# Carry-factor subtraction moved from VectorE to ScalarE in the layer-0 chunk loop; node-phase arena reordered and the layer-1 accumulator's clearing and semaphore bases moved earlier

A Trainium2 kernel in raw Bass, reviewed for correctness before it was run.

## The reference

~~~python
import numpy as np
import jax
import jax.numpy as jnp
def _softmax(x, axis=-1):
    return jax.nn.softmax(x, axis=axis)
def _gelu(x):
    return jax.nn.gelu(x, approximate=True)
def _silu(x):
    return jax.nn.silu(x)
def _sigmoid(x):
    return jax.nn.sigmoid(x)
def _layernorm(x, axis=-1, eps=1e-05):
    m = jnp.mean(x, axis=axis, keepdims=True)
    v = jnp.var(x, axis=axis, keepdims=True)
    return (x - m) / jnp.sqrt(v + eps)
def _scatter_add(tgt, idx, src, axis=0):
    return tgt.at[idx].add(src)
def _segment_sum(src, seg, n):
    return jax.ops.segment_sum(src, seg, n)
kernel_name = 'mk_gnn_resnorm_d2_gnn_r8_be14cf'
def setup_inputs(seed: int=0):
    np.random.seed(seed)
    _w = jnp.asarray
    def _rec_inputs():
        import jax
        import jax.numpy as jnp
        _gk = jax.random.key(seed)
        x = -0.000202 + 1 * jax.random.normal(jax.random.fold_in(_gk, 1), (6250, 128), jnp.float32)
        src = jax.random.randint(jax.random.fold_in(_gk, 2), (100000,), 0, 6250, jnp.int32)
        dst = jax.random.randint(jax.random.fold_in(_gk, 3), (100000,), 0, 6250, jnp.int32)
        _o = jnp.argsort(dst, stable=True)
        src = src[_o]
        dst = dst[_o]
        edge_attr_16 = 0.000196303 + 1.00016 * jax.random.normal(jax.random.fold_in(_gk, 11), (100000, 16), jnp.float32)
        return (x, src, dst, edge_attr_16)
    x, src, dst, edge_attr_16 = _rec_inputs()
    def _L0_gnn_setup():
        import jax, jax.numpy as jnp
        import numpy as np
        N_NODES = 6250
        N_EDGES = 200000
        D = 128
        H = 8
        DH = D // H
        FF = 512
        EPS = 1e-05
        def _layer_norm(x, g, b):
            mu = jnp.mean(x, axis=-1, keepdims=True)
            var = jnp.mean(jnp.square(x - mu), axis=-1, keepdims=True)
            return (x - mu) * jax.lax.rsqrt(var + EPS) * g + b
        key = jax.random.key(seed)
        ks = jax.random.split(key, 12)
        s = 0.05
        X = jax.random.normal(ks[0], (N_NODES, D), dtype=jnp.float32)
        edge_index = jax.random.randint(ks[1], (2, N_EDGES), 0, N_NODES, dtype=jnp.int64)
        return {'X': X, 'edge_index': edge_index, 'Wq': jax.random.normal(ks[2], (D, D), dtype=jnp.float32) * s, 'Wk': jax.random.normal(ks[3], (D, D), dtype=jnp.float32) * s, 'Wv': jax.random.normal(ks[4], (D, D), dtype=jnp.float32) * s, 'W0': jax.random.normal(ks[5], (D, D), dtype=jnp.float32) * s, 'ln1_g': jnp.ones((D,), dtype=jnp.float32), 'ln1_b': jnp.zeros((D,), dtype=jnp.float32), 'fc1_w': jax.random.normal(ks[6], (D, FF), dtype=jnp.float32) * s, 'fc1_b': jnp.zeros((FF,), dtype=jnp.float32), 'fc2_w': jax.random.normal(ks[7], (FF, D), dtype=jnp.float32) * s, 'fc2_b': jnp.zeros((D,), dtype=jnp.float32), 'ln2_g': jnp.ones((D,), dtype=jnp.float32), 'ln2_b': jnp.zeros((D,), dtype=jnp.float32)}
    _L0_gnn_all = _L0_gnn_setup()
    _L0_gnn_in = {k: v for k, v in _L0_gnn_all.items() if k in ('Wq', 'Wk', 'Wv', 'W0', 'ln1_g', 'ln1_b', 'fc1_w', 'fc1_b', 'fc2_w', 'fc2_b', 'ln2_g', 'ln2_b')}
    del _L0_gnn_all
    def _L1_gnn_setup():
        import jax, jax.numpy as jnp
        import numpy as np
        N = 6250
        IN_DIM = 128
        OUT_DIM = 128
        EA_DIM = 16
        REQ_DIM = 16
        E_TOTAL = 200000
        def _directional_msg(x, src, dst, edge_attr, req, W1, b1, W2, b2, n_nodes):
            x_j = x[src]
            req_e = jnp.broadcast_to(req, (src.shape[0], req.shape[-1]))
            m = jnp.concatenate([x_j, edge_attr, req_e], axis=-1)
            h = jax.nn.relu(m @ W1 + b1) @ W2 + b2
            return jax.ops.segment_sum(h, dst, num_segments=n_nodes)
        key = jax.random.key(seed)
        ks = jax.random.split(key, 16)
        cat_dim = IN_DIM + EA_DIM + REQ_DIM
        s = 0.02
        return {'x': jax.random.normal(ks[0], (N, IN_DIM), dtype=jnp.float32), 'edge_index': jax.random.randint(ks[1], (2, E_TOTAL), 0, N, dtype=jnp.int32), 'edge_attr': jax.random.normal(ks[2], (E_TOTAL, EA_DIM), dtype=jnp.float32), 'req_emb': jax.random.normal(ks[3], (1, REQ_DIM), dtype=jnp.float32), 'W1f': jax.random.normal(ks[4], (cat_dim, OUT_DIM), dtype=jnp.float32) * s, 'b1f': jnp.zeros((OUT_DIM,), dtype=jnp.float32), 'W2f': jax.random.normal(ks[5], (OUT_DIM, OUT_DIM), dtype=jnp.float32) * s, 'b2f': jnp.zeros((OUT_DIM,), dtype=jnp.float32), 'W1b': jax.random.normal(ks[6], (cat_dim, OUT_DIM), dtype=jnp.float32) * s, 'b1b': jnp.zeros((OUT_DIM,), dtype=jnp.float32), 'W2b': jax.random.normal(ks[7], (OUT_DIM, OUT_DIM), dtype=jnp.float32) * s, 'b2b': jnp.zeros((OUT_DIM,), dtype=jnp.float32), 'Wu': jax.random.normal(ks[8], (OUT_DIM, OUT_DIM), dtype=jnp.float32) * s, 'bu': jnp.zeros((OUT_DIM,), dtype=jnp.float32), 'eps': jnp.zeros((1,), dtype=jnp.float32)}
    _L1_gnn_all = _L1_gnn_setup()
    _L1_gnn_in = {k: v for k, v in _L1_gnn_all.items() if k in ('req_emb', 'W1f', 'b1f', 'W2f', 'b2f', 'W1b', 'b1b', 'W2b', 'b2b', 'Wu', 'bu', 'eps')}
    del _L1_gnn_all
    return {'x': x, 'src': src, 'dst': dst, 'edge_attr_16': edge_attr_16, 'L0_gnn_Wq': _L0_gnn_in['Wq'], 'L0_gnn_Wk': _L0_gnn_in['Wk'], 'L0_gnn_Wv': _L0_gnn_in['Wv'], 'L0_gnn_W0': _L0_gnn_in['W0'], 'L0_gnn_ln1_g': _L0_gnn_in['ln1_g'], 'L0_gnn_ln1_b': _L0_gnn_in['ln1_b'], 'L0_gnn_fc1_w': _L0_gnn_in['fc1_w'], 'L0_gnn_fc1_b': _L0_gnn_in['fc1_b'], 'L0_gnn_fc2_w': _L0_gnn_in['fc2_w'], 'L0_gnn_fc2_b': _L0_gnn_in['fc2_b'], 'L0_gnn_ln2_g': _L0_gnn_in['ln2_g'], 'L0_gnn_ln2_b': _L0_gnn_in['ln2_b'], 'L1_gnn_req_emb': _L1_gnn_in['req_emb'], 'L1_gnn_W1f': _L1_gnn_in['W1f'], 'L1_gnn_b1f': _L1_gnn_in['b1f'], 'L1_gnn_W2f': _L1_gnn_in['W2f'], 'L1_gnn_b2f': _L1_gnn_in['b2f'], 'L1_gnn_W1b': _L1_gnn_in['W1b'], 'L1_gnn_b1b': _L1_gnn_in['b1b'], 'L1_gnn_W2b': _L1_gnn_in['W2b'], 'L1_gnn_b2b': _L1_gnn_in['b2b'], 'L1_gnn_Wu': _L1_gnn_in['Wu'], 'L1_gnn_bu': _L1_gnn_in['bu'], 'L1_gnn_eps': _L1_gnn_in['eps']}
def reference(x, src, dst, edge_attr_16, L0_gnn_Wq, L0_gnn_Wk, L0_gnn_Wv, L0_gnn_W0, L0_gnn_ln1_g, L0_gnn_ln1_b, L0_gnn_fc1_w, L0_gnn_fc1_b, L0_gnn_fc2_w, L0_gnn_fc2_b, L0_gnn_ln2_g, L0_gnn_ln2_b, L1_gnn_req_emb, L1_gnn_W1f, L1_gnn_b1f, L1_gnn_W2f, L1_gnn_b2f, L1_gnn_W1b, L1_gnn_b1b, L1_gnn_W2b, L1_gnn_b2b, L1_gnn_Wu, L1_gnn_bu, L1_gnn_eps):
    import jax
    import jax.numpy as jnp
    def _L0_gnn_ref(X, edge_index, Wq, Wk, Wv, W0, ln1_g, ln1_b, fc1_w, fc1_b, fc2_w, fc2_b, ln2_g, ln2_b):
        import jax, jax.numpy as jnp
        import numpy as np
        N_NODES = 6250
        N_EDGES = 200000
        D = 128
        H = 8
        DH = D // H
        FF = 512
        EPS = 1e-05
        def _layer_norm(x, g, b):
            mu = jnp.mean(x, axis=-1, keepdims=True)
            var = jnp.mean(jnp.square(x - mu), axis=-1, keepdims=True)
            return (x - mu) * jax.lax.rsqrt(var + EPS) * g + b
        N = X.shape[0]
        src = edge_index[0]
        dst = edge_index[1]
        q = (X @ Wq).reshape(N, H, DH)
        k = (X @ Wk).reshape(N, H, DH)
        v = (X @ Wv).reshape(N, H, DH)
        scores = jnp.einsum('ehd,ehd->eh', q[dst], k[src]) / jnp.sqrt(jnp.float32(DH))
        m = jax.ops.segment_max(scores, dst, num_segments=N)
        ex = jnp.exp(scores - m[dst])
        denom = jax.ops.segment_sum(ex, dst, num_segments=N)
        alpha = ex / (denom[dst] + 1e-09)
        agg = jax.ops.segment_sum(alpha[:, :, None] * v[src], dst, num_segments=N)
        embedding = agg.reshape(N, D) @ W0
        h1 = _layer_norm(X + embedding, ln1_g, ln1_b)
        ff = jax.nn.relu(h1 @ fc1_w + fc1_b) @ fc2_w + fc2_b
        return _layer_norm(h1 + ff, ln2_g, ln2_b)
    def _L1_gnn_ref(x, edge_index, edge_attr, req_emb, W1f, b1f, W2f, b2f, W1b, b1b, W2b, b2b, Wu, bu, eps):
        import jax, jax.numpy as jnp
        import numpy as np
        N = 6250
        IN_DIM = 128
        OUT_DIM = 128
        EA_DIM = 16
        REQ_DIM = 16
        E_TOTAL = 200000
        def _directional_msg(x, src, dst, edge_attr, req, W1, b1, W2, b2, n_nodes):
            x_j = x[src]
            req_e = jnp.broadcast_to(req, (src.shape[0], req.shape[-1]))
            m = jnp.concatenate([x_j, edge_attr, req_e], axis=-1)
            h = jax.nn.relu(m @ W1 + b1) @ W2 + b2
            return jax.ops.segment_sum(h, dst, num_segments=n_nodes)
        n_nodes = x.shape[0]
        E = edge_index.shape[1] // 2
        req = req_emb.reshape(1, -1)
        x_self = x
        src_f, dst_f = (edge_index[0, :E], edge_index[1, :E])
        src_b, dst_b = (edge_index[0, E:], edge_index[1, E:])
        h_in = _directional_msg(x, src_f, dst_f, edge_attr[:E], req, W1f, b1f, W2f, b2f, n_nodes)
        h_out = _directional_msg(x, src_b, dst_b, edge_attr[E:], req, W1b, b1b, W2b, b2b, n_nodes)
        h = (1.0 + eps) * x_self + h_in + h_out
        return jax.nn.relu(h @ Wu + bu)
    edge_index = jnp.stack([src, dst])
    x = _layernorm(x + _L0_gnn_ref(x, edge_index, L0_gnn_Wq, L0_gnn_Wk, L0_gnn_Wv, L0_gnn_W0, L0_gnn_ln1_g, L0_gnn_ln1_b, L0_gnn_fc1_w, L0_gnn_fc1_b, L0_gnn_fc2_w, L0_gnn_fc2_b, L0_gnn_ln2_g, L0_gnn_ln2_b), axis=-1)
    x = _layernorm(x + _L1_gnn_ref(x, edge_index, edge_attr_16, L1_gnn_req_emb, L1_gnn_W1f, L1_gnn_b1f, L1_gnn_W2f, L1_gnn_b2f, L1_gnn_W1b, L1_gnn_b1b, L1_gnn_W2b, L1_gnn_b2b, L1_gnn_Wu, L1_gnn_bu, L1_gnn_eps), axis=-1)
    return x
_drawn_inputs = setup_inputs
def setup_inputs(seed=0):
    import zlib
    import numpy as np
    out = dict(_drawn_inputs(seed))
    spreads = {'L0_gnn_ln1_g': (1.0, 0.2),
     'L0_gnn_ln1_b': (0.0, 0.1),
     'L0_gnn_fc1_b': (0.0, 0.1),
     'L0_gnn_fc2_b': (0.0, 0.1),
     'L0_gnn_ln2_g': (1.0, 0.2),
     'L0_gnn_ln2_b': (0.0, 0.1),
     'L1_gnn_b1f': (0.0, 0.286),
     'L1_gnn_b2f': (0.0, 0.1),
     'L1_gnn_b1b': (0.0, 0.434),
     'L1_gnn_b2b': (0.0, 0.1),
     'L1_gnn_bu': (0.0, 0.1)}
    factors = {'edge_attr_16': 7.416, 'L0_gnn_Wq': 4.043, 'L0_gnn_Wk': 4.015}
    for name, (base, spread) in spreads.items():
        noise = np.random.default_rng([zlib.crc32(name.encode()), seed]).standard_normal(out[name].shape)
        drawn = base * np.exp(spread * noise) if base else spread * noise
        out[name] = jnp.asarray(drawn.astype(out[name].dtype))
    for name, factor in factors.items():
        out[name] = (out[name] * factor).astype(out[name].dtype)
    return out
~~~

## The kernel before

This version passed the check below.

Parts that the change does not touch are left out, as marked.

~~~python
from contextlib import ExitStack
import concourse.bass as bass
from concourse import mybir
F32 = mybir.dt.float32
BF16 = mybir.dt.bfloat16
I32 = mybir.dt.int32
ALU = mybir.AluOpType
ACT = mybir.ActivationFunctionType
AX_X = mybir.AxisListType.X
ds = bass.ds
P = 128
N = 6250
D = 128
E = 100000
H = 8
DH = D // H
FF = 512
FC = FF // P
EA = 16
HALF = E // 2
EPS = 1e-5
BIG = 1e30
NT = 125
TILES = N // NT
GRP = 5
GROUPS = TILES // GRP
assert TILES * NT == N and GROUPS * GRP == TILES
G = 4
CH = G * P
VT = 2 * TILES
BASE1 = -(-(HALF + CH) // CH) * CH
END1 = BASE1 + HALF
CP = 32
AW = DH + 1
RW = H * AW
LW = D + 1
U = 6
LAG = 4
TR, TC = 88, 3
TE = TR * TC
ITERS = -(-((E + (CH - 1) * (TILES + 1)) // CH + LAG) // U)
assert ITERS * U + LAG <= TE
MAGIC = 1.5 * 2 ** 23
BASE = 8
EP, EQ = 125, 400
def gnn_kernel(nc, x, src, dst, ea, wq, wk, wv, w0, ln1g, ln1b, fc1w, fc1b, fc2w, fc2b, ln2g, ln2b,
               req, w1f, b1f, w2f, b2f, w1b, b1b, w2b, b2b, wu, bu, eps, out):
    with ExitStack() as ctx:
        def dram(name, shape, dt):
            return nc.dram_tensor(name, shape, dt, kind="Internal").ap()
        def sb(name, shape, dt=F32):
            return ctx.enter_context(nc.sbuf_tensor(name, shape, dt))
        def sem(name):
            return ctx.enter_context(nc.semaphore(name))
# ... lines 55 to 99 left out
        ARENA = 38000
        arena = sb("arena", [P, ARENA])
        top = [0]
        def carve(n, start=None):
            if start is not None:
                top[0] = start
            a = arena[:, top[0]:top[0] + n]
            top[0] += n
            assert top[0] <= ARENA, top[0]
            return a
        PENW = CH + 8
        acc0 = carve((TILES + 1) * RW, 0)
        qsp = carve(TILES * 3 * D // 2).bitcast(BF16)
        zero0 = top[0]
        contrib = carve(2 * (H + G * RW))
        prod = carve(2 * CH)
# ... lines 116 to 123 left out
        kv = carve(U * kvw)
        zero1 = top[0]
        st = carve(U * CH // 2).bitcast(BF16)
        drow = carve(3 * CH)
# ... lines 128 to 136 left out
        xcp = carve(GRP * D)
        assert top[0] <= zero1 + U * CH // 2
        srci = carve(2 * EQ, 0).bitcast(I32)
        srcb = carve(EQ).bitcast(I32)
# ... lines 141 to 144 left out
        dstm = carve(2 * EQ)
        fill = carve(2 * CH)
        filli = carve(CH).bitcast(I32)
        assert top[0] <= TILES * RW
        carve(0, zero1 + U * CH // 2 + 3 * CH + 2 * U * G + G + H + RW)
        cnt = carve(VT)
        kcol = carve(TC)
        iota_u = carve(64)
        thr = carve(TILES)
        seg = carve(VT)
        nch = carve(VT)
        nchi = carve(VT).bitcast(I32)
        cum = carve(VT)
        spos = carve(VT)
        hotv = carve(VT)
        col = carve(8 * TC)
        tbe = carve(16 * 2 + 12)
        av = carve(GRP * D, (TILES + 1) * RW)
        rden = carve(GRP * H)
        nTa = carve(GRP * P)
        nTh = carve(GRP * P)
        nTx = carve(GRP * P)
        res = carve(GRP * D)
        res2 = carve(GRP * D)
        h1 = carve(GRP * D)
        h1c = carve(2 * GRP * D)
        ffT = carve(FC * GRP * P)
        norm1 = [carve(n) for n in (GRP * 6, GRP * 2, GRP, GRP)]
        norm2 = [carve(n) for n in (GRP * 6, GRP * 2, GRP, GRP)]
        yst = carve(GRP * 2 * D)
        acc1 = carve((VT + 1) * LW, 0)
        late = max(top[0], (TILES + 1) * RW + 17000)
        con1 = carve(3 * G * LW, late)
        eaT = carve(2 * P)
        deg3 = carve(GRP * 3)
        yg = carve(U * G * D)
        s1 = carve(U * CH)
        hid = carve(2 * CH)
        eat = carve(U * P)
        dcol1 = carve(U * G)
        idx1 = carve(U * G).bitcast(I32)
        late_end = top[0]
        aT = carve(GRP * P * 3, late_end - (U * G * D + U * CH + 2 * CH + U * P + 2 * U * G))
        degT = carve(GRP * P)
        fin = carve(GRP * D)
        norm3 = [carve(n) for n in (GRP * 6, GRP * 2, GRP, GRP)]
        fout = carve(GRP * D)
        fx = carve(3 * GRP * D)
        ps = ctx.enter_context(nc.psum_tensor("ps", [P, 8 * 512], F32))
        def bank(b, n=1):
            return ps[:, b * 512:(b + n) * 512]
        s_zero = sem("s_zero"); s_const = sem("s_const"); s_pool = sem("s_pool")
        s_w = sem("s_w"); s_w2 = sem("s_w2"); s_blk = sem("s_blk"); s_x = sem("s_x"); s_dst = sem("s_dst")
        s_wmm = sem("s_wmm"); s_wcp = sem("s_wcp")
        s_xTp = sem("s_xTp"); s_xT = sem("s_xT"); s_q = sem("s_q"); s_kv = sem("s_kv")
        s_qs = sem("s_qs"); s_kvst = sem("s_kvst"); s_kvo = sem("s_kvo"); s_kvfree = sem("s_kvfree"); s_kz = sem("s_kz")
        s_pre = sem("s_pre"); s_dst_out = sem("s_dst_out"); s_prev = sem("s_prev"); s_pen = sem("s_pen")
        s_cnt = sem("s_cnt"); s_seg = sem("s_seg"); s_tab = sem("s_tab"); s_tabo = sem("s_tabo")
        s_tabi = sem("s_tabi"); s_arr = sem("s_arr"); s_ea = sem("s_ea"); s_eac = sem("s_eac"); s_dv = sem("s_dv")
        s_init = sem("s_init"); s_bank = sem("s_bank"); s_pj = sem("s_pj"); s_xcp = sem("s_xcp"); s_wu = sem("s_wu"); s_mark = sem("s_mark")
        l_ld = [sem(f"l_ld{k}") for k in range(U)]
        l_ix = [sem(f"l_ix{k}") for k in range(U)]
        l_g = [sem(f"l_g{k}") for k in range(U)]
        l_hot = sem("l_hot"); l_kq = sem("l_kq"); l_kt = sem("l_kt"); l_kc = sem("l_kc"); l_prod = sem("l_prod"); l_s = sem("l_s")
        l_scr = sem("l_scr"); l_f = sem("l_f"); l_c = sem("l_c"); l_d = sem("l_d"); l_e = sem("l_e")
        l_pv = sem("l_pv"); l_agg = sem("l_agg"); l_acc = sem("l_acc"); l_over = sem("l_over"); l_dcr = sem("l_dcr"); l_rsc = sem("l_rsc"); l_at = sem("l_at"); m_over = sem("m_over")
        n_a = sem("n_a"); n_aTp = sem("n_aTp"); n_aT = sem("n_aT"); n_emb = sem("n_emb")
        n_v = [sem(f"n_v{k}") for k in range(3)]
        n_s = [sem(f"n_s{k}") for k in range(3)]
        n_h1 = sem("n_h1"); n_hTp = sem("n_hTp")
        n_hT = sem("n_hT"); n_f1 = sem("n_f1"); n_f1s = sem("n_f1s"); n_f2 = sem("n_f2")
        n_h1c = sem("n_h1c"); n_x1 = sem("n_x1"); n_x1c = sem("n_x1c"); n_xTp = sem("n_xTp"); n_xT = sem("n_xT")
        n_y = sem("n_y"); n_ys = sem("n_ys"); n_yo = sem("n_yo"); n_yfree = sem("n_yfree")
        m_zero = sem("m_zero"); m_pool = sem("m_pool")
        m_ld = [sem(f"m_ld{k}") for k in range(U)]
        m_ix = [sem(f"m_ix{k}") for k in range(U)]
        m_g = [sem(f"m_g{k}") for k in range(U)]
        m_hot = sem("m_hot"); m_eTp = sem("m_eTp"); m_eT = sem("m_eT"); m_u = sem("m_u")
        m_hid = sem("m_hid"); m_con = sem("m_con"); m_agg = sem("m_agg"); m_acc = sem("m_acc")
        f_deg = sem("f_deg"); f_tp = sem("f_tp"); f_t = sem("f_t"); f_o = sem("f_o"); f_r = sem("f_r"); f_b = sem("f_b"); f_x = sem("f_x")
        f_var = sem("f_var"); f_sd = sem("f_sd"); f_out = sem("f_out"); f_dma = sem("f_dma"); f_free = sem("f_free")
        block = ctx.enter_context(nc.Block())
        dst_halves = dst.rearrange("(h p c) -> p h c", h=2, c=EQ)
        src_halves = src.rearrange("(h p c) -> p h c", h=2, c=EQ)
        v3 = lambda a, b: a.rearrange("p (b c) -> p b c", b=b)
        def bases(eng, *pairs):
            for s_, lag in pairs:
                eng.sem_inc(s_, BASE - lag)
        def counter(eng, name, start):
            c = eng.alloc_register(name)
            eng.reg_mov(c, start)
            return c
        def passes(eng, one_pass):
            one_pass(0, None)
            with eng.Fori(0, GROUPS - 1) as i:
                one_pass(i + 1, i)
            one_pass(None, GROUPS - 1)
        def passes3(eng, one_pass, between=None):
            one_pass(0, None, None)
            one_pass(1, 0, None)
            if between:
                between()
            with eng.Fori(0, GROUPS - 2) as i:
                one_pass(i + 2, i + 1, i)
            one_pass(None, GROUPS - 1, GROUPS - 2)
            one_pass(None, None, GROUPS - 1)
        def linker(eng, s_):
            made = eng.alloc_register("made")
            eng.reg_mov(made, 0)
            def link(ins, apart=False):
                ins.then_inc(s_, 1)
                eng.reg_add(made, made, 1)
                if apart:
                    eng.wait_ge(s_, 1)
                eng.wait_ge(s_, made)
            return link
        @block.sync
        def _(sp):
# ... lines 263 to 325 left out
            with sp.Fori(0, n0) as i:
                for u in range(U):
                    off = sp.value_load(tab_sb[0][0:1, ds(4 * (i * U + (u + LAG)), 1)], min_val=0, max_val=E)
                    off2 = sp.value_load(tab_sb[0][0:1, ds(4 * (i * U + (u + LAG - 2)), 1)], min_val=0, max_val=E)
                    sp.wait_ge(s_init, 3)
                    sp.wait_ge(l_pv, used)
                    sp.dma_start(v3(idx, U)[:, u, :], i0[ds(off, CH)].rearrange("(p g) -> p g", g=G)).then_inc(l_ix[u], 16)
                    sp.dma_start(v3(dcol, U)[:, u, :], d0[ds(off + 1, CH)].rearrange("(p g) -> p g", g=G)).then_inc(l_ld[u], 16)
# ... lines 334 to 342 left out
            with sp.Fori(0, GROUPS) as i:
                sp.wait_ge(n_ys, i + 2)
                for h in range(2):
                    sp.dma_start(y_tab[ds(h * N + i * (GRP * NT), GRP * NT), :].rearrange("(t p) d -> p t d", p=NT),
                                 v3(yst, GRP)[0:NT, :, h * D:(h + 1) * D]).then_inc(n_yo, 16)
                sp.wait_ge(n_yo, 32 * i + 32)
                sp.sem_inc(n_yfree, 1)
            sp.wait_ge(m_pool, 5)
# ... lines 351 to 355 left out
            with sp.Fori(0, n1) as i:
                for u in range(U):
                    off = sp.value_load(tab_sb[1][0:1, ds(4 * (i * U + (u + LAG)), 1)], min_val=0, max_val=END1)
                    sp.wait_ge(m_pool, 5)
                    sp.wait_ge(m_hid, free6)
                    sp.dma_start(v3(idx1, U)[:, u, :], i1[ds(off, CH)].rearrange("(p g) -> p g", g=G)).then_inc(m_ix[u], 16)
                    sp.dma_start(v3(dcol1, U)[:, u, :], d1[ds(off, CH)].rearrange("(p g) -> p g", g=G)).then_inc(m_ld[u], 16)
# ... lines 363 to 365 left out
            with sp.Fori(0, GROUPS) as i:
# ... lines 367 to 370 left out
                sp.sem_inc(f_free, 1)
            sp.wait_ge(n_yo, 32 * GROUPS)
        @block.gpsimd
        def _(pool):
# ... lines 375 to 410 left out
            g.memset(acc0, 0.0).then_inc(s_init, 1)
            pool.wait_ge(s_qs, GROUPS + 1)
            pool.wait_ge(s_kvo, 16 * GROUPS)
            g.memset(kv[:, (U - 1) * kvw:], 0.0).then_inc(s_kz, 1)
            g.memset(kv[:, (U - 3) * kvw:(U - 1) * kvw], 0.0).then_inc(s_kz, 1)
# ... lines 416 to 423 left out
            with pool.Fori(0, n0):
                for u in range(U):
                    pool.wait_ge(s_init, 3)
                    pool.wait_ge(l_pv, slot_free)
                    pool.wait_ge(l_ix[u], landed)
                    for t in range(G):
# ... lines 430 to 432 left out
                pool.reg_add(landed, landed, 16)
            pool.wait_ge(l_over, 3)
            g.memset(con1, 1.0).then_inc(m_pool, 1)
            g.memset(eaT, 1.0).then_inc(m_pool, 1)
            g.memset(deg3, 1.0).then_inc(m_pool, 1)
            g.memset(yg, 0.0).then_inc(m_pool, 1)
            g.memset(arena[:, late + 3 * G * LW + 2 * P + GRP * 3 + U * G * D:late_end], 0.0).then_inc(m_pool, 1)
            def pool_pass(new, mid, old):
                if old is not None:
                    pool.wait_ge(n_x1, old + 1)
                    g.tensor_copy(xs[:, ds(old * (GRP * D), GRP * D)], res2).then_inc(n_x1c, 1)
                if new is not None:
                    pool.wait_ge(n_h1, new + 1)
# ... lines 446 to 449 left out
            pool.wait_ge(m_pool, 5)
            pool.wait_ge(n_yo, 32 * GROUPS)
            pool.reg_mov(slot_free, BASE - U + 1)
            pool.reg_mov(landed, 16)
# ... lines 454 to 456 left out
            with pool.Fori(0, n1):
                for u in range(U):
                    pool.wait_ge(m_pool, 5)
                    pool.wait_ge(m_hid, slot_free)
                    pool.wait_ge(m_ix[u], landed)
                    for t in range(G):
# ... lines 463 to 465 left out
                pool.reg_add(landed, landed, 16)
            pool.wait_ge(m_over, 3)
            def pool_last(new, old):
                if new is not None:
# ... lines 470 to 473 left out
        def _(act):
# ... lines 475 to 495 left out
            act.dma_start(reql[:, G * EA:G * EA + 1], req.rearrange("a f -> f a"), allow_slow_non_contiguous=True).then_inc(s_w2, 16)
            act.dma_start(b2col[:, 0:1], b2f.rearrange("(p a) -> p a", a=1)).then_inc(s_w2, 16)
            act.dma_start(b2col[:, 1:2], b2b.rearrange("(p a) -> p a", a=1)).then_inc(s_w2, 16)
            act.sem_inc(s_kvst, 1)
            with act.Fori(0, GROUPS) as i:
                act.wait_ge(s_xTp, i + 1)
                a.activation(xT, bank(2, 2)[:, 0:GRP * P], ACT.Copy).then_inc(s_xT, 1)
                act.wait_ge(s_kv, i + 1)
                act.wait_ge(s_kvfree, i + 1)
                a.activation(kvst[:, ds((i % 2) * (GRP * 2 * D), GRP * 2 * D)], bank(4, 4)[:, 0:GRP * 2 * D], ACT.Copy).then_inc(s_kvst, 1)
            act.wait_ge(s_wmm, 1)
            a.activation(w2u[:, 0:2 * D], bank(0)[:, 0:2 * D], ACT.Copy).then_inc(s_wcp, 1)
            act.wait_ge(s_wmm, 2)
            a.activation(w1blk[G * EA:G * EA + 1, :].rearrange("p (k g d) -> p k g d", k=2, g=G),
                         bank(1)[G * EA:G * EA + 1, 0:2 * D].rearrange("p (k d) -> p k d", k=2)[:, :, None, :].to_broadcast([1, 2, G, D]),
                         ACT.Copy).then_inc(s_wcp, 1)
            act.wait_ge(s_wmm, 3)
            a.activation(w2u[:, 0:2 * D], bank(2)[:, 0:2 * D], ACT.Copy).then_inc(s_wcp, 1)
            a.activation(dbu[:, :], bank(3)[0:3, 0:D], ACT.Copy).then_inc(s_wcp, 1)
            act.wait_ge(s_init, 3)
            n0 = act.value_load(iters_sb[0:1, 0:1], min_val=1, max_val=ITERS)
            for s_, below in ((l_kc, 0), (l_scr, 0), (l_e, 0), (l_dcr, 1), (l_rsc, 1)):
                act.sem_inc(s_, BASE - below)
            last_ = counter(act, "act_last", BASE)
            now = counter(act, "act_now", BASE + 1)
            landed_ = counter(act, "act_landed", 48)
            con_s = v3(contrib, 2)
            with act.Fori(0, n0) as i:
                for u in range(U):
                    into = act.value_load(tab_sb[0][0:1, ds(4 * (i * U + u) + 2, 1)], min_val=0, max_val=TILES * RW)
                    act.wait_ge(l_ld[u], landed_)
                    a.activation(dcr, v3(dcol, U)[:, u, :], ACT.Identity, bias=nj[0][:, ds(i * U + (u + LAG), 1)]).then_inc(l_dcr, 1)
                    act.wait_ge(l_kt, now)
                    act.wait_ge(l_prod, last_)
                    a.activation(v3(kts, 2)[:, u % 2, :], bank(2 + u % 2), ACT.Copy).then_inc(l_kc, 1)
                    act.wait_ge(l_agg, last_)
                    kp = keep[:, ds(i * U + u, 1)]
                    a.activation(rsc, bank(6 + (u - 4) % 2)[:, 0:H], ACT.Identity, scale=kp, bias=kp).then_inc(l_rsc, 1)
                    act.wait_ge(l_s, now)
                    a.activation(v3(stk, 2)[0:H, (u - 1) % 2, :], bank(4)[0:H, :], ACT.Copy).then_inc(l_scr, 1)
                    act.wait_ge(l_d, now)
                    dps = bank(5)[:, 0:40]
                    c = con_s[:, (u - 2) % 2, :]
                    a.activation(c[:, H:].rearrange("p (g h w) -> p g h w", g=G, h=H)[:, :, :, DH],
                                 dps[:, 0:G * H].rearrange("p (g h) -> p g h", g=G), ACT.Exp)
                    a.activation(c[0:1, 0:H], dps[0:1, G * H:G * H + H], ACT.Exp).then_inc(l_e, 1)
                    act.wait_ge(l_acc, now)
                    a.activation(acc0[:, ds(into, RW)], v3(cur, 2)[:, u % 2, :], ACT.Copy)
                    act.reg_add(last_, last_, 1)
                    act.reg_add(now, now, 1)
                act.reg_add(landed_, landed_, 48)
            a.activation(mark[:, 2:3], eps_ln[:, :], ACT.Copy).then_inc(l_over, 1)
            act.wait_ge(l_over, 3)
            def sqrt(k, at, norm):
                act.wait_ge(n_v[k], at + 1)
                a.activation(norm[2], v3(norm[1], GRP)[:, :, 1], ACT.Sqrt, bias=eps_ln[:, :]).then_inc(n_s[k], 1)
            def relu(new, c):
                act.wait_ge(n_f1, new * FC + (c + 1))
                a.activation(v3(ffT, FC)[:, c, :], bank(4 + 2 * (c % 2), 2)[:, 0:GRP * P], ACT.Relu,
                             bias=fc1b_sb[:, c:c + 1]).then_inc(n_f1s, 1)
            def act_pass(new, mid, old):
                if mid is not None:
                    act.wait_ge(n_hTp, mid + 1)
                    a.activation(nTh, bank(0, 2)[:, 0:GRP * P], ACT.Copy).then_inc(n_hT, 1)
                    relu(mid, 0)
                if old is not None:
                    sqrt(1, old, norm2)
# ... lines 563 to 574 left out
                if old is not None:
                    act.wait_ge(n_xTp, old + 2)
                    a.activation(nTx, bank(0, 2)[:, 0:GRP * P], ACT.Copy).then_inc(n_xT, 1)
                    act.wait_ge(n_y, old + 1)
                    act.wait_ge(n_yfree, old + 1)
# ... lines 580 to 582 left out
            act.wait_ge(m_pool, 5)
            bases(act, (m_eT, 0), (m_con, 1))
            act.wait_ge(s_tabi, 80)
            n1 = act.value_load(iters_sb[0:1, 1:2], min_val=1, max_val=ITERS)
            hid_s = v3(hid, 2)
            con1_s = con1.rearrange("p (u g w) -> p u g w", u=3, g=G)
            with act.Fori(0, n1) as i:
                for u in range(U):
                    act.wait_ge(m_eTp, i * U + (u + 1 + BASE))
                    a.activation(v3(eaT, 2)[0:G * EA, u % 2, :], bank(4 * (u % 2))[0:G * EA, 0:P], ACT.Copy).then_inc(m_eT, 1)
                    act.wait_ge(m_hid, i * U + (u - 1 + 1 + BASE))
                    act.wait_ge(m_agg, i * U + (u - 4 + 1 + BASE))
                    a.activation(con1_s[:, (u - 1) % 3, :, 0:D], v3(hid_s[:, (u - 1) % 2, :], G), ACT.Relu).then_inc(m_con, 1)
            a.activation(mark[:, 3:4], eps_ln[:, :], ACT.Copy).then_inc(m_over, 1)
            act.wait_ge(m_over, 3)
            act.sem_inc(f_r, 1)
            def act_last(new, old):
                if new is not None:
                    act.wait_ge(f_tp, new + 1)
                    a.activation(v3(fx[:, GRP * D:2 * GRP * D], GRP),
                                 v3(acc1[:, ds(new * (GRP * LW) + TILES * LW, GRP * LW)], GRP)[:, :, 0:D], ACT.Copy).then_inc(f_b, 1)
                if old is not None:
                    act.wait_ge(f_o, old + 1)
                    act.wait_ge(f_out, old + 1)
                    a.activation(fin, bank(6, 2)[:, 0:GRP * D], ACT.Relu).then_inc(f_r, 1)
                    act.wait_ge(f_var, old + 1)
                    a.activation(norm3[2], v3(norm3[1], GRP)[:, :, 1], ACT.Sqrt, bias=eps_ln[:, :]).then_inc(f_sd, 1)
                if new is not None:
                    act.wait_ge(f_tp, new + 2)
# ... lines 612 to 615 left out
        def _(pe):
# ... lines 617 to 636 left out
            pe.wait_ge(s_cnt, 1)
            pe.wait_ge(s_kvst, GROUPS + 1)
            mm(bank(7)[:, 0:VT], ones[0:EP, :], cnt[0:EP, 0:VT]).then_inc(s_seg, 1)
            pe.wait_ge(s_w2, 16 * (9 + 6 + 5 + 8 + 3))
            pe.wait_ge(s_blk, 7)
            pe.wait_ge(s_qs, GROUPS + 1)
            for k in range(2):
                last = tp(bank(0)[:, k * D:(k + 1) * D], w2wu[:, k * D:(k + 1) * D], ident[:, :])
# ... lines 645 to 665 left out
            with pe.Fori(0, n0) as i:
                for u in range(U):
                    tile = pe.value_load(tab_sb[0][0:1, ds(4 * (i * U + (u + LAG)) + 1, 1)], min_val=0, max_val=(TILES - 1) * 3 * D)
                    pe.wait_ge(l_g[u], landed_)
                    pe.wait_ge(l_kc, last_)
                    for t in range(G):
                        last = tp(bank(2 + u % 2)[:, t * P:(t + 1) * P], kv_s[:, u, t, 0:D], ident[:, :])
                    last.then_inc(l_kt, 1)
                    pe.wait_ge(l_hot, now)
                    pe.wait_ge(l_prod, last_)
                    for k in range(3):
                        last = mm(bank(u % 2), qsp[:, ds(tile + k * D, D)], st_s[:, u, :], start=(k == 0), stop=(k == 2))
                    last.then_inc(l_kq, 1)
                    pe.wait_ge(l_prod, now)
                    pe.wait_ge(l_scr, last_)
                    mm(bank(4)[0:H, :], blockones[:, :], v3(prod, 2)[:, (u - 1) % 2, :]).then_inc(l_s, 1)
                    pe.wait_ge(l_c, now)
                    pe.wait_ge(l_e, last_)
                    dps = bank(5)[:, 0:40]
                    w = (u - 2) % 2
# ... lines 686 to 688 left out
                    mm(dps[0:1, G * H:G * H + H], ucar[0:CP + H, w:w + 1], minus[:, :], start=True, stop=False)
                    mm(dps[0:1, G * H:G * H + H], both[:, 0, 0:1], minus_low[:, :], start=False, stop=True).then_inc(l_d, 1)
                    pe.wait_ge(l_pv, now)
                    pe.wait_ge(l_acc, last_)
                    agg = bank(6 + (u - 3) % 2)[:, 0:H + RW]
                    c = con_s[:, (u - 3) % 2, :]
                    hot = s_hot.rearrange("p (u g n) -> p u g n", u=U, g=G)[:, (u - 3) % U]
                    mm(agg, hot[:, 0, :], c[:, 0:H + RW], start=True, stop=False)
                    for t in range(1, G):
                        last = mm(agg[:, H:], hot[:, t, :], c[:, H + t * RW:H + (t + 1) * RW], start=False, stop=(t == G - 1))
                    last.then_inc(l_agg, 1)
                    pe.reg_add(last_, last_, 1)
                    pe.reg_add(now, now, 1)
                pe.reg_add(landed_, landed_, 16 * G)
            mm(bank(1)[0:1, 0:1], ones[:, 0:1], ones[:, 0:1]).then_inc(l_over, 1)
            pe.wait_ge(l_over, 3)
            def transposes(src, done):
                for t in range(GRP):
# ... lines 707 to 753 left out
            pe.wait_ge(m_pool, 5)
            pe.wait_ge(n_ys, GROUPS + 1)
            bases(pe, (m_eTp, 0), (m_u, 1), (m_agg, 2))
            pe.wait_ge(s_tabi, 80)
# ... lines 758 to 760 left out
            with pe.Fori(0, n1) as i:
                for u in range(U):
# ... lines 763 to 767 left out
                    pe.wait_ge(m_eT, i * U + (u - 1 + 1 + BASE))
                    pe.wait_ge(m_hid, i * U + (u - 3 + 1 + BASE))
                    mm(bank(1 + (u - 1) % 2), v3(eaT, 2)[0:G * EA + 1, (u - 1) % 2, :], w1blk[:, ds(way, CH)]).then_inc(m_u, 1)
                    pe.wait_ge(m_con, i * U + (u - 2 + 1 + BASE))
                    pe.wait_ge(m_acc, i * U + (u - 4 + 1 + BASE))
                    agg = bank(3 + 2 * ((u - 2) % 2))[:, 0:LW]
                    for t in range(G):
                        last = mm(agg, hot1[:, (u - 2) % U, t, :], con1_s[:, (u - 2) % 3, t, :], start=(t == 0), stop=(t == G - 1))
                    last.then_inc(m_agg, 1)
            mm(bank(7)[0:1, 0:1], ones[:, 0:1], ones[:, 0:1]).then_inc(m_over, 1)
            pe.wait_ge(m_over, 3)
            pe.sem_inc(f_tp, 1)
            def pe_last(new, old):
# ... lines 781 to 801 left out
        def _(dve):
# ... lines 803 to 841 left out
            with dve.Fori(0, GROUPS) as i:
# ... lines 843 to 848 left out
                link(v.tensor_copy(part[:, :, 1, :], r))
                tt(part[:, :, 2, :], r, part[:, :, 1, :], ALU.subtract).then_inc(s_qs, 1)
                for t in range(GRP):
                    for h in range(2):
# ... lines 853 to 858 left out
            def chunk_table(l):
# ... lines 860 to 892 left out
                link(ts(below, k, 0.0, float(nv), ALU.is_lt, ALU.mult))
                link(tt(which, which, below, ALU.add))
                for j in range(TC):
                    link(ts(hotv[0:TR, 0:nv], iota_row[0:TR, 0:nv], which[:, j:j + 1], None, ALU.is_equal))
# ... lines 897 to 899 left out
                link(tt(off, off, tile, ALU.add))
                link(ts(below, which, float(nv), float(2 * end), ALU.is_ge, ALU.mult))
                link(tt(off, off, below, ALU.add))
                link(ts(off, off, float(end), None, ALU.min))
                link(ts(way, which, float(TILES), None, ALU.is_ge))
# ... lines 905 to 909 left out
                ts(entry[:, :, 1], tile, float(3 * D), None, ALU.mult)
                ts(entry[:, :, 2], which, float((RW, LW)[l]), None, ALU.mult)
                ts(entry[:, :, 3], way, float(CH), None, ALU.mult)
                link(ts(tbe[0:TR, 32 + 4 * l:32 + 4 * l + TC], tile, -float(NT), None, ALU.mult))
# ... lines 914 to 922 left out
            n0 = dve.value_load(iters_sb[0:1, 0:1], min_val=1, max_val=ITERS)
            for s_, below in ((l_hot, 0), (l_prod, 0), (l_c, 0), (l_pv, 0), (l_acc, 0), (l_f, 1), (l_at, 1)):
                dve.sem_inc(s_, BASE - below)
            last_ = counter(dve, "dve_last", BASE)
            landed_ = counter(dve, "dve_landed", 48)
            kv_s = kv.rearrange("p (u g d) -> p u g d", u=U, g=G)
            hot = s_hot.rearrange("p (u g n) -> p u g n", u=U, g=G)
            pen_s = v3(pen, 3)
            F, SC = v3(fmx, 2), v3(stk, 2)
            con_s, cur_s = v3(contrib, 2), v3(cur, 2)
            with dve.Fori(0, n0) as i:
                for u in range(U):
                    dve.wait_ge(l_ld[u], landed_)
                    ts(v3(st, U)[:, u, :], v3(drow, 3)[:, u % 3, :], iota_col[:, :], None, ALU.is_equal).then_inc(l_hot, 1)
                    dve.wait_ge(l_kc, last_)
                    dve.wait_ge(l_kq, last_)
                    tt(v3(prod, 2)[:, (u - 1) % 2, :].rearrange("d (p g) -> d p g", g=G),
                       bank((u - 1) % 2).rearrange("d (p g) -> d p g", g=G),
                       v3(kts, 2)[:, (u - 1) % 2, :].rearrange("d (g p) -> d p g", g=G), ALU.mult).then_inc(l_prod, 1)
                    w = (u - 2) % 2
                    dve.wait_ge(l_scr, last_)
                    dve.wait_ge(l_c, last_)
                    before = F[0:H, 1 - w, CH - 1:CH]
                    pn = pen_s[0:H, (u - 2) % 3, :]
                    tt(ucar[0:H, w:w + 1], before, pn[:, 0:1], ALU.add)
                    v.tensor_tensor_scan(F[0:H, w, :], pn[:, 0:CH], SC[0:H, w, :], before, op0=ALU.add, op1=ALU.max).then_inc(l_f, 1)
                    dve.wait_ge(l_f, last_)
                    v.tensor_tensor_scan(SC[CP:CP + H, w, ::-1], pn[:, CH:0:-1], F[0:H, w, ::-1], -BIG, op0=ALU.add, op1=ALU.max).then_inc(l_c, 1)
                    dve.wait_ge(l_dcr, last_)
                    tt(hot[:, u, :, :], iota_row[:, None, :].to_broadcast([P, G, P]), dcr[:, :, None].to_broadcast([P, G, P]), ALU.is_equal)
                    dve.wait_ge(l_e, last_)
                    c = con_s[:, (u - 3) % 2, :]
                    rows_ = c[:, H:].rearrange("p (g h w) -> p g h w", g=G, h=H)
                    ts(c[0:1, 0:H], c[0:1, 0:H], 1.0, None, ALU.subtract)
                    tt(rows_[:, :, :, 0:DH], kv_s[:, (u - 3) % U, :, D:2 * D].rearrange("p g (h w) -> p g h w", h=H),
                       rows_[:, :, :, DH:AW].to_broadcast([P, G, H, DH]), ALU.mult).then_inc(l_pv, 1)
                    dve.wait_ge(l_rsc, last_)
                    dve.wait_ge(l_acc, last_)
                    at = atmp.rearrange("p (h w) -> p h w", h=H)
                    tt(at, cur_s[:, (u + 1) % 2, :].rearrange("p (h w) -> p h w", h=H), rsc[:, :, None].to_broadcast([P, H, AW]), ALU.mult).then_inc(l_at, 1)
                    dve.wait_ge(l_at, last_)
                    tt(cur_s[:, u % 2, :], atmp, bank(6 + (u - 4) % 2)[:, H:H + RW], ALU.add).then_inc(l_acc, 1)
                    dve.reg_add(last_, last_, 1)
                dve.reg_add(landed_, landed_, 48)
            v.memset(mark[:, 0:1], 0.0).then_inc(l_over, 1)
            dve.wait_ge(l_over, 3)
            def statistics(t3, var, norm):
                for t in range(GRP):
                    last = v.bn_stats(norm[0][:, t * 6:(t + 1) * 6], t3[:, t, :])
                link(last, apart=True)
                for t in range(GRP):
                    last = v.bn_aggr(norm[1][:, 2 * t:2 * t + 2], norm[0][:, t * 6:(t + 1) * 6])
                last.then_inc(var, 1)
            def normalise(to, t3, norm):
                link(v.reciprocal(norm[3], norm[2]))
                for t in range(GRP):
                    last = ts(to[:, t, :], t3[:, t, :], norm[1][:, 2 * t:2 * t + 1], norm[3][:, t:t + 1], ALU.subtract, ALU.mult)
                return last
            r3, q3, h3, a4 = v3(res, GRP), v3(res2, GRP), v3(h1, GRP), av.rearrange("p (t h w) -> p t h w", t=GRP, h=H)
            rowb = lambda k: rows[:, k:k + 1, :].to_broadcast([P, GRP, D])
            rd = rden.rearrange("p (t h) -> p t h", t=GRP)
# ... lines 984 to 1002 left out
                    link(tt(q3, q3, xg(old), ALU.add))
                    statistics(q3, n_v[2], norm2)
                if new is not None:
                    dve.wait_ge(n_emb, new + 1)
                    link(tt(r3, xg(new), v3(bank(0, 2)[:, 0:GRP * D], GRP), ALU.add))
                    statistics(r3, n_v[0], norm1)
                if old is not None:
                    dve.wait_ge(n_s[2], old + 1)
                    normalise(q3, q3, norm2).then_inc(n_x1, 1)
                if new is not None:
                    dve.wait_ge(n_s[0], new + 1)
                    link(normalise(r3, r3, norm1))
                    link(tt(r3, r3, rowb(0), ALU.mult))
                    if mid is not None:
                        dve.wait_ge(n_hTp, mid + 1)
                        dve.wait_ge(n_h1c, mid + 1)
                    tt(h3, r3, rowb(1), ALU.add).then_inc(n_h1, 1)
            def table_of_layer_1():
                chunk_table(1)
                dve.sem_inc(s_tab, 1)
            passes3(dve, dve_pass, table_of_layer_1)
            dve.wait_ge(n_y, GROUPS)
            dve.wait_ge(n_x1c, GROUPS + 1)
            dve.wait_ge(n_yo, 32 * GROUPS)
            v.memset(acc1, 0.0).then_inc(m_zero, 1)
            dve.wait_ge(m_zero, 1)
            dve.wait_ge(m_pool, 5)
            dve.wait_ge(s_tabi, 80)
            n1 = dve.value_load(iters_sb[0:1, 1:2], min_val=1, max_val=ITERS)
            bases(dve, (m_hot, 0), (m_hid, 1), (m_acc, 3))
            hot1 = s1.rearrange("p (u g n) -> p u g n", u=U, g=G)
            with dve.Fori(0, n1) as i:
                for u in range(U):
                    dve.wait_ge(m_ld[u], (i + 1) * 32)
                    entry = i * U + (u + LAG)
                    for t in range(G):
                        last = ts(hot1[:, u, t, :], iota_row[:, :], v3(dcol1, U)[:, u, t:t + 1], nj[1][:, ds(entry, 1)],
                                  ALU.subtract, ALU.is_equal)
                    last.then_inc(m_hot, 1)
                    dve.wait_ge(m_u, i * U + (u - 1 + 1 + BASE))
                    dve.wait_ge(m_con, i * U + (u - 3 + 1 + BASE))
                    tt(v3(hid, 2)[:, (u - 1) % 2, :], bank(1 + (u - 1) % 2), v3(yg, U)[:, (u - 1) % U, :], ALU.add).then_inc(m_hid, 1)
                    into = dve.value_load(tab_sb[1][0:1, ds(4 * (i * U + (u + LAG - 3)) + 2, 1)], min_val=0, max_val=VT * LW)
                    dve.wait_ge(m_agg, i * U + (u - 3 + 1 + BASE))
                    dve.wait_ge(m_acc, i * U + (u - 4 + 1 + BASE))
                    sums = acc1[:, ds(into, LW)]
                    tt(sums, sums, bank(3 + 2 * ((u - 3) % 2))[:, 0:LW], ALU.add).then_inc(m_acc, 1)
            d33, f3, o3 = v3(deg3, GRP), v3(fin, GRP), v3(fout, GRP)
            v.memset(mark[:, 1:2], 0.0).then_inc(m_over, 1)
            dve.wait_ge(m_over, 3)
            def dve_last(new, old):
                if new is not None:
                    dve.wait_ge(f_tp, new + 1)
                    for k in range(2):
                        part = v3(acc1[:, ds(new * (GRP * LW) + k * TILES * LW, GRP * LW)], GRP)
                        v.tensor_copy(d33[:, :, k:k + 1], part[:, :, D:LW])
                    v.tensor_copy(v3(fx[:, 0:GRP * D], GRP), v3(acc1[:, ds(new * (GRP * LW), GRP * LW)], GRP)[:, :, 0:D]).then_inc(f_deg, 1)
                if old is not None:
                    dve.wait_ge(f_r, old + 2)
# ... lines 1062 to 1068 left out
_INS = ['x', 'src', 'dst', 'edge_attr_16', 'L0_gnn_Wq', 'L0_gnn_Wk', 'L0_gnn_Wv', 'L0_gnn_W0', 'L0_gnn_ln1_g',
# ... lines 1070 to 1072 left out
_OUTS = [((6250, 128), 'float32')]
def kernel(**inputs):
# ... lines 1075 to 1080 left out
    for name in _INS:
        a = _np.ascontiguousarray(inputs[name])
        arrays[f"in_{name}_dram"] = a
        args.append(nc.dram_tensor(f"in_{name}_dram", a.shape, _mybir.dt.from_np(a.dtype), kind="ExternalInput").ap())
    for i, (shape, dtype) in enumerate(_OUTS):
        dt = _mybir.dt.from_np(_np.dtype(dtype))
        args.append(nc.dram_tensor(f"out_{i}_dram", shape, dt, kind="ExternalOutput").ap())
# ... lines 1088 to 1092 left out
~~~

## The change

The change takes work off VectorE. In the layer-0 chunk loop, ScalarE now forms `exp(...) - 1` itself, with an in-place Identity activation behind a new semaphore `l_x`, so VectorE loses one small instruction per chunk. Between the layers, `nTx` and `res2` move above the bytes of `acc1`, so VectorE can clear `acc1` as soon as its own node passes end. That clear then overlaps the last transposes, the y projection and the y stores. The layer-1 semaphore bases are raised at the same point so that the other engines are not held back by the clear.

~~~diff
--- before.py
+++ after.py
@@ -162,16 +162,17 @@
         av = carve(GRP * D, (TILES + 1) * RW)
         rden = carve(GRP * H)
         nTa = carve(GRP * P)
         nTh = carve(GRP * P)
-        nTx = carve(GRP * P)
         res = carve(GRP * D)
-        res2 = carve(GRP * D)
         h1 = carve(GRP * D)
         h1c = carve(2 * GRP * D)
         ffT = carve(FC * GRP * P)
         norm1 = [carve(n) for n in (GRP * 6, GRP * 2, GRP, GRP)]
         norm2 = [carve(n) for n in (GRP * 6, GRP * 2, GRP, GRP)]
+        assert top[0] >= (VT + 1) * LW
+        nTx = carve(GRP * P)
+        res2 = carve(GRP * D)
         yst = carve(GRP * 2 * D)
         acc1 = carve((VT + 1) * LW, 0)
         late = max(top[0], (TILES + 1) * RW + 17000)
         con1 = carve(3 * G * LW, late)
@@ -206,9 +207,9 @@
         l_ix = [sem(f"l_ix{k}") for k in range(U)]
         l_g = [sem(f"l_g{k}") for k in range(U)]
         l_hot = sem("l_hot"); l_kq = sem("l_kq"); l_kt = sem("l_kt"); l_kc = sem("l_kc"); l_prod = sem("l_prod"); l_s = sem("l_s")
         l_scr = sem("l_scr"); l_f = sem("l_f"); l_c = sem("l_c"); l_d = sem("l_d"); l_e = sem("l_e")
-        l_pv = sem("l_pv"); l_agg = sem("l_agg"); l_acc = sem("l_acc"); l_over = sem("l_over"); l_dcr = sem("l_dcr"); l_rsc = sem("l_rsc"); l_at = sem("l_at"); m_over = sem("m_over")
+        l_pv = sem("l_pv"); l_agg = sem("l_agg"); l_acc = sem("l_acc"); l_over = sem("l_over"); l_dcr = sem("l_dcr"); l_rsc = sem("l_rsc"); l_at = sem("l_at"); l_x = sem("l_x"); m_over = sem("m_over")
         n_a = sem("n_a"); n_aTp = sem("n_aTp"); n_aT = sem("n_aT"); n_emb = sem("n_emb")
         n_v = [sem(f"n_v{k}") for k in range(3)]
         n_s = [sem(f"n_s{k}") for k in range(3)]
         n_h1 = sem("n_h1"); n_hTp = sem("n_hTp")
@@ -513,9 +514,9 @@
             a.activation(w2u[:, 0:2 * D], bank(2)[:, 0:2 * D], ACT.Copy).then_inc(s_wcp, 1)
             a.activation(dbu[:, :], bank(3)[0:3, 0:D], ACT.Copy).then_inc(s_wcp, 1)
             act.wait_ge(s_init, 3)
             n0 = act.value_load(iters_sb[0:1, 0:1], min_val=1, max_val=ITERS)
-            for s_, below in ((l_kc, 0), (l_scr, 0), (l_e, 0), (l_dcr, 1), (l_rsc, 1)):
+            for s_, below in ((l_kc, 0), (l_scr, 0), (l_e, 0), (l_dcr, 1), (l_rsc, 1), (l_x, 1)):
                 act.sem_inc(s_, BASE - below)
             last_ = counter(act, "act_last", BASE)
             now = counter(act, "act_now", BASE + 1)
             landed_ = counter(act, "act_landed", 48)
@@ -537,9 +538,11 @@
                     dps = bank(5)[:, 0:40]
                     c = con_s[:, (u - 2) % 2, :]
                     a.activation(c[:, H:].rearrange("p (g h w) -> p g h w", g=G, h=H)[:, :, :, DH],
                                  dps[:, 0:G * H].rearrange("p (g h) -> p g h", g=G), ACT.Exp)
-                    a.activation(c[0:1, 0:H], dps[0:1, G * H:G * H + H], ACT.Exp).then_inc(l_e, 1)
+                    a.activation(c[0:1, 0:H], dps[0:1, G * H:G * H + H], ACT.Exp).then_inc(l_x, 1)
+                    act.wait_ge(l_x, last_)
+                    a.activation(c[0:1, 0:H], c[0:1, 0:H], ACT.Identity, bias=-1.0).then_inc(l_e, 1)
                     act.wait_ge(l_acc, now)
                     a.activation(acc0[:, ds(into, RW)], v3(cur, 2)[:, u % 2, :], ACT.Copy)
                     act.reg_add(last_, last_, 1)
                     act.reg_add(now, now, 1)
@@ -952,9 +955,8 @@
                     tt(hot[:, u, :, :], iota_row[:, None, :].to_broadcast([P, G, P]), dcr[:, :, None].to_broadcast([P, G, P]), ALU.is_equal)
                     dve.wait_ge(l_e, last_)
                     c = con_s[:, (u - 3) % 2, :]
                     rows_ = c[:, H:].rearrange("p (g h w) -> p g h w", g=G, h=H)
-                    ts(c[0:1, 0:H], c[0:1, 0:H], 1.0, None, ALU.subtract)
                     tt(rows_[:, :, :, 0:DH], kv_s[:, (u - 3) % U, :, D:2 * D].rearrange("p g (h w) -> p g h w", h=H),
                        rows_[:, :, :, DH:AW].to_broadcast([P, G, H, DH]), ALU.mult).then_inc(l_pv, 1)
                     dve.wait_ge(l_rsc, last_)
                     dve.wait_ge(l_acc, last_)
@@ -1020,17 +1022,16 @@
             def table_of_layer_1():
                 chunk_table(1)
                 dve.sem_inc(s_tab, 1)
             passes3(dve, dve_pass, table_of_layer_1)
+            bases(dve, (m_hot, 0), (m_hid, 1), (m_acc, 3))
+            v.memset(acc1, 0.0).then_inc(m_zero, 1)
             dve.wait_ge(n_y, GROUPS)
             dve.wait_ge(n_x1c, GROUPS + 1)
-            dve.wait_ge(n_yo, 32 * GROUPS)
-            v.memset(acc1, 0.0).then_inc(m_zero, 1)
             dve.wait_ge(m_zero, 1)
             dve.wait_ge(m_pool, 5)
             dve.wait_ge(s_tabi, 80)
             n1 = dve.value_load(iters_sb[0:1, 1:2], min_val=1, max_val=ITERS)
-            bases(dve, (m_hot, 0), (m_hid, 1), (m_acc, 3))
             hot1 = s1.rearrange("p (u g n) -> p u g n", u=U, g=G)
             with dve.Fori(0, n1) as i:
                 for u in range(U):
                     dve.wait_ge(m_ld[u], (i + 1) * 32)
~~~

## The check

The check is the build for the chip, then a run in the instruction-level simulator with its race detector on. The run must end, and the outputs must be finite and agree with the reference within bounds. The ways it can end:

A. it passes
B. a data race: two accesses to the same memory (SBUF, PSUM or DRAM) that nothing orders, a PSUM bank conflict among them
C. a semaphore race: a wait that different increments can meet, or an increment or clear that is not ordered with a wait and can change what the wait sees
D. deadlock or hang: instructions wait on each other for ever, whether the build finds the cycle, the simulator stops, or the run times out
E. NaN or inf turns up in an output or on the way
F. wrong values: finite, but they differ from the reference by more than the check allows
G. a read of memory that was never written or still holds another tile's data, or an access out of bounds
H. the build refuses the kernel: no space, an operand or instruction that the hardware rules do not allow, or a check of the builder such as low-precision accumulation
I. the chip stops the program with an error

## The review, before the run

**Arena arithmetic.** `acc1` covers columns 0 to 13029 (101 × 129). From 6936 the new order gives:
- `av` to 7576, `rden` to 7616, `nTa` to 8256, `nTh` to 8896
- `res` to 9536, `h1` to 10176, `h1c` to 11456, `ffT` to 14016
- `norm1` and `norm2` to 14116, so the new assert holds
- `nTx` to 14756, `res2` to 15396, `yst` to 16676

The total is unchanged, so `yst`, `late` (23936) and everything after keep their addresses.

**Early `v.memset(acc1, 0.0)`.** Everything still in that range must be dead when VectorE leaves `passes3`.
- `ffT`, `nTh` and `h1` are read by TensorE before the last `n_f2`. VectorE needs that result for the second layer norm of group 4.
- `av` and `nTa` are consumed before `n_emb`, which VectorE waits for.
- GpSimd reads `h1` to make `h1c`. VectorE needs `h1c` of group 4 in its last pass. The wait is in omitted lines, but the earlier version would have raced without it.
- `acc0`, `rden` and `res` appear to be VectorE's alone by then.

The buffers still live are `res2` (GpSimd copy, `n_x1c`), `nTx` (`n_y`) and `yst` (`n_yo`). All three start above 13029.

**Dropped `n_yo` wait on VectorE.** `yst` never overlapped `acc1`. Trip 0 of layer 1 reads stale bank 5 while ScalarE might still be reading y from it, so an order is needed. It exists through `dve.wait_ge(m_ld[u], (i + 1) * 32)`. SP issues the `dcol1` load only after its y-store loop has passed `n_ys` ≥ 6 and `n_yo` ≥ 160.

**Early `bases`.** `sem_inc` is a sequencer operation and no longer implies that VectorE has finished. Each user of these semaphores was checked:
- TensorE waits `n_ys >= GROUPS + 1`. That lies downstream of the last `n_x1`, which is VectorE's last instruction in `passes3`, so bank reuse is ordered.
- GpSimd waits `m_pool` and `n_yo` before gathering.
- SP writes only `late` buffers, after `m_pool`.
- ScalarE's `con1` write at trip k needs `m_hid` ≥ k+8. The base is 7, so it needs VectorE's trip k itself.
- No other engine touches `acc1` in the loop. VectorE keeps its own `m_zero` wait.

**Layer-0 counts.** `l_x` starts at 7. Trip k raises it to 8+k and waits for `last_` = 8+k, so the in-place read after write is covered.

`l_e` still rises once per trip, now after the Identity. VectorE trip k waits `l_e` ≥ 8+k, so ScalarE trip k−1 is done, which wrote chunk k−3, the one VectorE uses. TensorE reads `c[:, 0:H + RW]` after `l_pv`. The subtracted row is therefore ordered through `l_e` and VectorE, just as the DH column already was.

Slot reuse: ScalarE trip k writes slot (k−2)%2 after `l_agg` ≥ 8+k, so TensorE has finished chunk k−4. Bank 5 is rewritten only after `l_e`, which is now later than before. No cycle appears, since ScalarE's added wait is only on its own previous instruction.

**Numerics.** Identity computes a single fp32 multiply-add with scale 1 and bias −1, the same result as the old subtract. The Trainium skill's page on activation LUTs lists identity as a filler in every table set, and the loop already mixes Identity with Exp.

**Least trusted place.** `ACT.Identity, bias=-1.0` is the only visible activation with a nonzero float bias; the others pass tensors, such as `bias=eps_ln[:, :]`. The ScalarE page says the instruction accepts an immediate bias. A builder that materialises only certain constants could still refuse it, and nothing visible settles that. The second doubt is the omitted part of `dve_pass`, which carries the `h1c` ordering.

Chances: A 0.63, B 0.07, C 0.03, D 0.01, E 0.01, F 0.02, G 0.01, H 0.21, I 0.01.

Forecast: A

## The result

The version passed the check.

## Which parts matter

Each of these was run through the same check:

- the change without its part at lines 541 to 541 (from `a.activation(c[0:1, 0:H], dps[0:1, G * H:G * H + H], ACT.Exp).then_inc`) of the kernel before: passed the check
- the change without its part at lines 1024 to 1032 (from `dve.wait_ge(n_y, GROUPS)`) of the kernel before: passed the check

## Why

**Clearing `acc1` early.** `acc1` is `carve((VT + 1) * LW, 0)`, columns 0 to 13029. In the old order `nTx` sat at 8896 to 9536 and `res2` at 10176 to 10816, both inside it. The old clear therefore had to come after TensorE's reads of `nTx` (`dve.wait_ge(n_y, GROUPS)` gives that order) and after GpSimd's reads of `res2` (`dve.wait_ge(n_x1c, GROUPS + 1)`).

In the new order they start at 14116 and 14756, and `yst` stays at 15396. The new `assert top[0] >= (VT + 1) * LW` checks 14116 against 13029. An early clear with the old layout would have raced with both readers (not run).

What still lies under `acc1`, such as `ffT`, `h1` and `h1c`, must be dead when VectorE leaves `passes3`. The waits that show this for the last group, group 9, are partly in lines left out. The pass with the race detector on is the evidence there.

**Early semaphore bases.** VectorE now raises `m_hot`, `m_hid` and `m_acc` before its clear is done. TensorE still stops at `pe.wait_ge(n_ys, GROUPS + 1)`, which lies behind the last `n_x1`. GpSimd still stops at `m_pool` and at `pool.wait_ge(n_yo, 32 * GROUPS)`. ScalarE's first `con1` write needs `m_hid` ≥ 8 against a base of 7, so it needs VectorE's trip 0. VectorE's own `dve.wait_ge(m_zero, 1)` still stands before the first add into `acc1`.

**The dropped `n_yo` wait.** `yst` overlaps `acc1` in neither layout. VectorE's trip 0 reads bank 5 after `m_agg` ≥ 6, a value that TensorE's base supplies only after its `n_ys` wait. The `m_ld` path through SP orders it as well.

The change without lines 1024 to 1032 also passed. That run has the later clear and the later bases on the new layout, so the reordered arena passes the check with either order.

**The in-place Identity.** `l_x` starts at 7. Trip k's Exp raises it to 8+k, and `act.wait_ge(l_x, last_)` asks for 8+k. A base of 8 would have let the wait pass before the Exp finished; a base of 6 would have hung it (neither run).

`l_e` still rises once per trip, now on the Identity. VectorE's trip k needs ScalarE's trip k−1, which handled chunk k−3, the chunk VectorE uses. TensorE reads `c[:, 0:H + RW]` after `l_pv`, so it comes after the Identity too. Its rewrite of bank 5 also waits on `l_e`, which is later than before.

**The value.** By reading, Identity with scale 1 and bias −1 gives the same fp32 result as the deleted `ts(... 1.0, None, ALU.subtract)`. The pass does not confirm this. The change without line 541 restores the plain Exp, while the VectorE subtraction, at line 956 of the kernel before, stays deleted. As listed, nothing subtracts 1 in that run, and it passed.

By the code, `rsc` then becomes `keep * (1 + exp)` instead of `keep * exp` for the node of a chunk's first edge. That is at most one node per chunk, in about 246 chunks at most, of 6250 nodes. Why the bounds absorb it is not shown. The exactness of the carry factor therefore rests on reading, while the run settles that the build accepts `bias=-1.0` and that the detector finds no race.

## On a chip

No run on a chip is shown. The ordering of the in-place read rests on the code's `l_x` wait; the chip's `exp` comes from a fitted table, which the Trainium skill's page on activation LUTs measures at up to 165 ULP off on inputs in [1, 2).

## The review in hindsight

The forecast was right. The deciding steps were the arena sums (14116 against 13029) and the `l_x` count (base 7, raised to 8+k, waited for at 8+k). The check of each user of the early bases closed the other risk.

Some of its counts were off. `GROUPS` is `TILES // GRP` = 10, so the last group is group 9, not group 4, and SP's y-store loop ends at `n_ys` ≥ 11 and `n_yo` ≥ 320, not 6 and 160. The ordering arguments that use them hold with the right numbers.

The place it trusted least, `ACT.Identity, bias=-1.0`, was a doubt about what the builder accepts, and the pass settled it. The 0.21 on H was an open question that no printed line could close.

One argument was thinner than it sounded. For `h1c` it said that "the earlier version would have raced without it". That assumes VectorE is the reader of `h1c`, in lines left out. The earlier version's `n_x1c` wait could by itself have ordered GpSimd's read of `h1` before the clear. The pass shows that the order exists, though not by which line.

Its numerics step was sound as code reading. It could not know that the check also passes with the subtraction absent.

## What to carry to other kernels

When a clear is moved ahead of waits, list every buffer under its bytes with column numbers, and find the last access to each, read or write, on every engine. When a semaphore base is raised earlier, check for each waiter what else still holds it back. When an instruction is inserted into a counted chain, work out its base against the first wait. A pass shows little about a value that the check does not feel: here the version with no subtraction of 1 passed as well.
